# A change to a kernel

A Trainium2 kernel in raw Bass. Each change is traced through the code before it is run; then its result is given, and at the end why.

## The inputs

From the reference program:

~~~python
kernel_name = 'mk_pixart_resid_d4_seqx_r8_9f5b7a'
~~~

The reference program's inputs, by name, type and shape:

~~~text
x: float32 [2, 512, 128]
cond_1024: float32 [2, 128]
ctx_1024: float32 [2, 77, 128]
mask_BxS_bf0: bool [2, 512]
mask_BxS2_bf0: bool [2, 77]
L0_xcond_q_mu: float32 [1, 1, 128]
L0_xcond_q_logsig: float32 [1, 1, 128]
L0_xcond_lnkv_g: float32 [128]
L0_xcond_lnkv_b: float32 [128]
L0_xcond_lnq_g: float32 [128]
L0_xcond_lnq_b: float32 [128]
L0_xcond_lnm_g: float32 [128]
L0_xcond_lnm_b: float32 [128]
L0_xcond_lnp_g: float32 [128]
L0_xcond_lnp_b: float32 [128]
L0_xcond_wk: float32 [128, 128]
L0_xcond_bk: float32 [128]
L0_xcond_wv: float32 [128, 128]
L0_xcond_bv: float32 [128]
L0_xcond_wq: float32 [128, 128]
L0_xcond_bq: float32 [128]
L0_xcond_wu: float32 [128, 128]
L0_xcond_bu: float32 [128]
L0_xcond_w1: float32 [128, 128]
L0_xcond_b1: float32 [128]
L0_xcond_w2: float32 [128, 128]
L0_xcond_b2: float32 [128]
L0_ffn_gate_w: float32 [8, 128]
L0_ffn_experts_gate_up: float32 [8, 352, 128]
L0_ffn_experts_down: float32 [8, 128, 176]
L0_ffn_shared_gate_w: float32 [352, 128]
L0_ffn_shared_up_w: float32 [352, 128]
L0_ffn_shared_down_w: float32 [128, 352]
L0_ffn_shared_expert_gate_w: float32 [1, 128]
L1_xcond_W_att: float32 [256, 128]
L1_xcond_V_att: float32 [128, 1]
L1_xcond_Wi: float32 [256, 384]
L1_xcond_Uh: float32 [128, 384]
L1_xcond_b: float32 [384]
L1_ffn_router_w: float32 [128, 16]
L1_ffn_expert_bias: float32 [16]
L1_ffn_shared_w1: float32 [1, 128, 512]
L1_ffn_shared_w2: float32 [1, 128, 512]
L1_ffn_shared_w3: float32 [1, 512, 128]
L1_ffn_routed_w1: float32 [16, 128, 128]
L1_ffn_routed_w2: float32 [16, 128, 128]
L1_ffn_routed_w3: float32 [16, 128, 128]
L2_xcond_attn1_wq: float32 [128, 1024]
L2_xcond_attn1_wk: float32 [128, 1024]
L2_xcond_attn1_wv: float32 [128, 1024]
L2_xcond_attn1_wo: float32 [1024, 128]
L2_xcond_attn1_bo: float32 [128]
L2_xcond_attn2_wq: float32 [128, 1024]
L2_xcond_attn2_wk: float32 [128, 1024]
L2_xcond_attn2_wv: float32 [128, 1024]
L2_xcond_attn2_wo: float32 [1024, 128]
L2_xcond_attn2_bo: float32 [128]
L2_xcond_ff_w1: float32 [128, 1024]
L2_xcond_ff_b1: float32 [1024]
L2_xcond_ff_w2: float32 [512, 128]
L2_xcond_ff_b2: float32 [128]
L2_xcond_norm1_w: float32 [128, 256]
L2_xcond_norm1_b: float32 [256]
L2_xcond_norm2_w: float32 [128, 256]
L2_xcond_norm2_b: float32 [256]
L2_xcond_norm3_w: float32 [128, 256]
L2_xcond_norm3_b: float32 [256]
L2_ffn_fast_b: float32 [16, 16]
L2_ffn_w_fc: float32 [512, 128]
L2_ffn_w_proj: float32 [128, 512]
L2_ffn_u: float32 [512, 16]
L2_ffn_v: float32 [16, 128]
L2_ffn_gate: float32 []
L3_xcond_n1_w: float32 [6, 256, 128]
L3_xcond_n1_b: float32 [6, 256]
L3_xcond_n2_w: float32 [6, 256, 128]
L3_xcond_n2_b: float32 [6, 256]
L3_xcond_n3_w: float32 [6, 256, 128]
L3_xcond_n3_b: float32 [6, 256]
L3_xcond_qkv_w: float32 [6, 384, 128]
L3_xcond_so_w: float32 [6, 128, 128]
L3_xcond_cq_w: float32 [6, 128, 128]
L3_xcond_ck_w: float32 [6, 128, 128]
L3_xcond_cv_w: float32 [6, 128, 128]
L3_xcond_co_w: float32 [6, 128, 128]
L3_xcond_f1_w: float32 [6, 512, 128]
L3_xcond_f1_b: float32 [6, 512]
L3_xcond_f2_w: float32 [6, 128, 512]
L3_xcond_f2_b: float32 [6, 128]
L3_ffn_g1: float32 [128]
L3_ffn_g2: float32 [128]
L3_ffn_Wq: float32 [128, 128]
L3_ffn_Wkc: float32 [32, 128]
L3_ffn_Wvc: float32 [32, 128]
L3_ffn_Wo: float32 [128, 128]
L3_ffn_Wr: float32 [8, 128]
L3_ffn_expert_bias: float32 [8]
L3_ffn_sW1: float32 [128, 128]
L3_ffn_sW2: float32 [128, 128]
L3_ffn_sW3: float32 [128, 128]
L3_ffn_eW1: float32 [8, 128, 128]
L3_ffn_eW2: float32 [8, 128, 128]
L3_ffn_eW3: float32 [8, 128, 128]
~~~

## The kernel

This version passes the check below. Parts that the changes do not touch are left out, as marked.

~~~python
import concourse.bass as bass
from concourse import mybir
from contextlib import ExitStack
import math
import numpy as np
F32 = mybir.dt.float32
BF16 = mybir.dt.bfloat16
U8 = mybir.dt.uint8
ALU = mybir.AluOpType
ACT = mybir.ActivationFunctionType
AX = mybir.AxisListType.X
AXY = mybir.AxisListType.XY
B, T, D, S = 2, 512, 128, 77
NT = B * T
P = 128
TT = T // P
NTT = NT // P
# ... lines 18 to 25 left out
class Steps:
    def __init__(self, k, stage, lanes, lead=0, **steps):
        self.sems, self.place, self.size, self.lead, self.lanes = {}, {}, {}, lead, lanes
        for engine, names in steps.items():
            names = names.split()
            self.size[engine] = len(names)
            for lane in range(lanes):
                self.sems[engine, lane] = k.semaphore(f"{stage}_{engine}_{lane}")
            for i, name in enumerate(names):
                assert name not in self.place, name
                self.place[name] = (engine, i)
    def sem(self, name, lane=0):
        return self.sems[self.place[name][0], lane], 1
    def at(self, name, lane=0, round=0):
        engine, i = self.place[name]
        return self.sems[engine, lane], round * self.size[engine] + (i + 1 + self.lead * self.size[engine])
    def prime(self, eng, engine):
        for lane in range(self.lanes):
            eng.sem_inc(self.sems[engine, lane], self.lead * self.size[engine])
class Core:
    def __init__(self, nc, ctx, dram, layout):
        def sb(name, shape, dt=F32):
            return ctx.enter_context(nc.sbuf_tensor(name, shape, dt))
# ... lines 49 to 52 left out
        self.cond = sb("condT", [P, B])
# ... lines 54 to 56 left out
        self.ident = sb("ident", [P, P])
# ... lines 58 to 62 left out
        self.ps = ctx.enter_context(nc.psum_tensor("ps", [P, 8, 512], F32))
        self.signals = []
    def semaphore(self, name):
        self.signals.append(self.nc.alloc_semaphore(name))
        return self.signals[-1]
# ... lines 68 to 73 left out
    def weights(self, ctx, pack):
        rows = self.layout[pack]
        whole = ctx.enter_context(self.nc.sbuf_tensor("w_" + pack, [P, sum(n for _, _, n in rows)], F32))
        parts, at = {}, 0
# ... lines 78 to 83 left out
def center_pe(k, pe, st, name, src, width, banks, ready, weights=None):
# ... lines 85 to 88 left out
def variance_pe(k, pe, st, name, width, banks, sq=None, rnd=0):
# ... lines 90 to 94 left out
def square_act(k, act, st, name, width, banks, sq=None, rnd=0, shift=0.0):
# ... lines 96 to 100 left out
def rstd_act(k, act, st, name, width, banks, rstd=None, rnd=0):
# ... lines 102 to 109 left out
def norm_dve(k, dve, st, name, dst, width, banks, rstd=None, rnd=0, shift=None):
# ... lines 111 to 120 left out
def ln_pe(k, pe, st, name, src, width, banks, lanes, ready, rnd=0):
# ... lines 122 to 129 left out
def ln_act(k, act, st, name, width, banks, lanes, rnd=0):
# ... lines 131 to 142 left out
def ln_dve(k, dve, st, name, src, dst, width, banks, lanes, rnd=0, affine=None):
# ... lines 144 to 156 left out
def setup_stage(k, packs):
    nc = k.nc
    with ExitStack() as ctx:
        made = k.semaphore("constants_made")
        landed = k.semaphore("inputs_landed")
        block = ctx.enter_context(nc.Block())
        @block.sync
        def _(sp):
            sp.dma_start(k.x[:], k.dram["x"]).then_inc(landed, 16)
            sp.dma_start(k.ctxT[:], k.dram["ctx"]).then_inc(landed, 16)
            sp.dma_start(k.cond[:], k.dram["cond"]).then_inc(landed, 16)
# ... lines 168 to 171 left out
        def _(pool):
            nc.gpsimd.memset(k.ident[:], 0.0).then_inc(made, 1)
            nc.gpsimd.memset(k.mean_w[:], 1.0 / D).then_inc(made, 1)
# ... lines 175 to 180 left out
            nc.gpsimd.tensor_tensor(k.center[:], k.ident[:], k.mean_w[:], ALU.subtract).then_inc(made, 1)
# ... lines 182 to 197 left out
def store_stage(k, out):
    nc = k.nc
    with ExitStack() as ctx:
        stored = k.semaphore("result_stored")
# ... lines 202 to 206 left out
def slots_stage(k, w):
    nc, ps = k.nc, k.ps
    ROUNDS = 3
    SCALE = math.sqrt(D)
    with ExitStack() as ctx:
        def sb(name, shape, dt=F32):
            return ctx.enter_context(nc.sbuf_tensor("s0_" + name, shape, dt))
# ... lines 214 to 217 left out
        identb, ones3 = sb("identb", [P, P], BF16), sb("ones3", [P, T], BF16)
# ... lines 219 to 221 left out
        top, ssum = sb("top", [P, B]), sb("ssum", [P, B])
# ... lines 223 to 226 left out
        pre = Steps(k, "s0pre", 2,
                    pe="x.cent c.cent x.var c.var key val wqk cc vw ct", act="x.sq c.sq x.ln x.rstd c.ln c.rstd",
                    dve="x.norm c.norm c.affine kT vT kraw kk cs hi rest mid3 rest2 lo vws slots crow xb")
        st = Steps(k, "s0", 2,
                   pe="q.cent q.var logit colsum upd m.cent m.var w1 w2 p.cent p.var",
                   act="q.sq q.ln q.rstd e cs.ln cs.inv m.sq m.ln m.rstd gelu p.sq p.ln p.rstd",
                   dve="q.norm top inv attn updn mid m.norm w2o p.norm slots")
        end = k.semaphore("s0_added")
        block = ctx.enter_context(nc.Block())
        @block.gpsimd
        def _(pool):
            nc.gpsimd.memset(ones3[:], 1.0).then_inc(*one.sem("ones3"))
            nc.gpsimd.tensor_copy(identb[:], k.ident[:]).then_inc(*one.sem("identb"))
            pool.wait_ge(*one.at("identb"))
        @block.tensor
        def _(pe):
# ... lines 243 to 255 left out
            for r in range(ROUNDS):
# ... lines 257 to 269 left out
                if r == 0:
# ... lines 271 to 274 left out
                    for c in range(B):
                        pe.wait_ge(*pre.at("cs", c))
                        M(ps[0:S, 2 + 4 * c, 0:D], vT[:, c], w["wu"], start=True, stop=True).then_inc(*pre.sem("vw", c))
                    pe.wait_ge(*one.at("identb"))
                    for c in range(B):
                        pe.wait_ge(*pre.at("vws", c))
                        M(ps[0:3, 2 + 4 * c, 0:S], c3[0:S, c], identb[0:S, 0:S], start=True, stop=True).then_inc(*pre.sem("ct", c))
# ... lines 282 to 303 left out
        def _(act):
            A = nc.scalar.activation
            nc.scalar.preload_act_table_set("natural_log_exp_and_others")
            A(sig[:], w["q_logsig"], ACT.Exp).then_inc(*one.sem("sig"))
# ... lines 308 to 312 left out
            for r in range(ROUNDS):
                square_act(k, act, st, "q", T, QB, rnd=r, shift=cb[:, min(r, 1):min(r, 1) + 1])
                rstd_act(k, act, st, "q", T, QB, rnd=r)
                for c in range(B):
                    act.wait_ge(*st.at("top", c, r))
                    A(e[0:S, c], ps[0:S, 2 + 4 * c], ACT.Exp, bias=top[0:S, c:c + 1], accum_out=ssum[0:S, c:c + 1])\
                        .then_inc(*st.sem("e", c))
                for c in range(B):
                    act.wait_ge(*st.at("colsum", c, r))
                    A(rsum[:, c], ps[:, 3 + 4 * c], ACT.Ln).then_inc(*st.sem("cs.ln", c))
                    act.wait_ge(*st.at("cs.ln", c, r))
                    A(rsum[:, c], rsum[:, c], ACT.Exp, scale=-1.0).then_inc(*st.sem("cs.inv", c))
# ... lines 325 to 327 left out
                for c in range(B):
                    act.wait_ge(*st.at("w1", c, r))
                    A(hid[:, c], ps[:, 1 + 4 * c], ACT.Gelu, bias=b1p[:, 0:1]).then_inc(*st.sem("gelu", c))
# ... lines 331 to 334 left out
        def _(dve):
# ... lines 336 to 346 left out
            V.tensor_tensor(base[:], k.cond[:], w["b2"].broadcast_to([P, B]), ALU.add).then_inc(*one.sem("base"))
# ... lines 348 to 366 left out
            for c in range(B):
                rest = cs[0:S, c:c + 1]
                dve.wait_ge(*pre.at("cs", c))
                V.tensor_copy(c3[0:S, c, 0:1], rest).then_inc(*pre.sem("hi", c))
                dve.wait_ge(*pre.at("hi", c))
                V.tensor_tensor(rest, rest, c3[0:S, c, 0:1], ALU.subtract).then_inc(*pre.sem("rest", c))
                dve.wait_ge(*pre.at("rest", c))
                V.tensor_copy(c3[0:S, c, 1:2], rest).then_inc(*pre.sem("mid3", c))
                dve.wait_ge(*pre.at("mid3", c))
                V.tensor_tensor(rest, rest, c3[0:S, c, 1:2], ALU.subtract).then_inc(*pre.sem("rest2", c))
                dve.wait_ge(*pre.at("rest2", c))
                V.tensor_copy(c3[0:S, c, 2:3], rest).then_inc(*pre.sem("lo", c))
            for c in range(B):
                dve.wait_ge(*pre.at("vw", c))
                dve.wait_ge(*pre.at("lo", c))
                V.tensor_copy(vw[0:S, c], ps[0:S, 2 + 4 * c, 0:D]).then_inc(*pre.sem("vws", c))
# ... lines 383 to 387 left out
            for r in range(ROUNDS):
                norm_dve(k, dve, st, "q", lambda c: y[:, c], T, QB, rnd=r, shift=cb[:, min(r, 1):min(r, 1) + 1])
                for c in range(B):
                    dve.wait_ge(*st.at("logit", c, r))
                    V.tensor_reduce(top[0:S, c:c + 1], ps[0:S, 2 + 4 * c], AX, ALU.max, negate=True).then_inc(*st.sem("top", c))
# ... lines 393 to 422 left out
def norm_stage(k, label, dst=None, gains=None, w=None, b=None):
    nc, ps = k.nc, k.ps
    dst = k.xn if dst is None else dst
    BANKS = ((0, 2), (4, 6))
    with ExitStack() as ctx:
        st = Steps(k, label, 2, pe=LNC_PE.format("x"), act=LN_ACT.format("x"), dve=LNC_DVE.format("x"))
# ... lines 429 to 445 left out
        def _(dve):
            norm_dve(k, dve, st, "x", lambda c: dst[:, c], T, BANKS)
            if n:
                dve.wait_ge(*ga.at("emb"))
                nc.vector.tensor_tensor(gains[:], ps[:, 1, 0:n * B].rearrange("p (j b) -> p j b", b=B),
                                        b.unsqueeze(2).broadcast_to([P, n, B]), ALU.add).then_inc(*ga.sem("bias"))
                dve.wait_ge(*ga.at("bias"))
# ... lines 453 to 457 left out
class Experts:
    def __init__(self, k, ctx, label, dram):
# ... lines 460 to 463 left out
        self.landed = [k.semaphore(f"{label}_experts_landed{i}") for i in range(len(self.parts))]
# ... lines 465 to 469 left out
def moe_stage(k, label, kind, E, I, n_shared, experts, w):
    nc, ps = k.nc, k.ps
    N = E + n_shared
# ... lines 473 to 475 left out
    with ExitStack() as ctx:
        def sb(name, shape, dt=F32):
            return ctx.enter_context(nc.sbuf_tensor(f"{label}_{name}", shape, dt))
        logit, sel, eq, pick1, pick2 = (sb(n, [P, NTT, E]) for n in ("logit", "sel", "eq", "pick1", "pick2"))
        gate, rest = sb("gate", [P, NTT, N]), sb("rest", [P, NTT, N])
# ... lines 481 to 486 left out
        identb = sb("identb", [P, P], BF16)
# ... lines 488 to 498 left out
        th = sb("th", [P, 3, T])
        h, bg = sb("h", [P, NR, T]), sb("bg", [P, 3, T])
        st = Steps(k, label, 1, pe=" ".join(f"g{u} u{u}" for u in range(NU)), act=" ".join(f"t{u}" for u in range(NU)))
# ... lines 502 to 505 left out
        filled = k.semaphore(f"{label}_filled")
        turned = k.semaphore(f"{label}_turned")
        rows_in = k.semaphore(f"{label}_rows_in")
        ended = k.semaphore(f"{label}_ended")
# ... lines 510 to 551 left out
        def _(act):
# ... lines 553 to 558 left out
            if kind == "sigmoid":
                act.wait_ge(*rt.at("logits"))
                nc.scalar.activation(logit[:], lg[:, :, 0:E], ACT.Tanh, scale=0.5).then_inc(*rt.sem("prob"))
# ... lines 562 to 564 left out
            if kind == "scores":
                nc.scalar.activation(sg[:], lg[:, :, E], ACT.Tanh, scale=0.5).then_inc(*rt.sem("shared_tanh"))
            for u in range(NU + LAG):
# ... lines 568 to 580 left out
                nc.scalar.activation(th[:, u % 3], ps[:, GB[u % 2]], ACT.Tanh, scale=0.5).then_inc(*st.sem(f"t{u}"))
# ... lines 582 to 584 left out
        def _(pool):
            G = nc.gpsimd
            G.tensor_copy(identb[:], k.ident[:]).then_inc(filled, 1)
            G.tensor_tensor(third[:], k.ident[0:NG, 0:N], k.ident[0:NG, N:2 * N], ALU.add).then_inc(filled, 1)
            pool.wait_ge(filled, 2)
            G.tensor_tensor(third[:], third[:], k.ident[0:NG, 2 * N:3 * N], ALU.add).then_inc(filled, 1)
# ... lines 591 to 593 left out
            if N * I < cuts * P:
                G.memset(take[:, N * I:], 0.0).then_inc(filled, 1)
# ... lines 596 to 598 left out
            for u in range(NU):
                pool.wait_ge(*ac.at(f"c{u}"))
                pool.wait_ge(*fr.at(f"p{u}"))
                G.tensor_tensor(h[:, u % NR], h[:, u % NR], bg[:, u % 3], ALU.mult).then_inc(*dn.sem(f"h{u}"))
        @block.vector
        def _(dve):
# ... lines 605 to 607 left out
            def wide(a):
                return a[:].unsqueeze(2).broadcast_to([P, NTT, E])
            def over_tokens(a):
                return a.unsqueeze(1).broadcast_to([P, NTT, E])
            def silu(u):
# ... lines 613 to 615 left out
                V.scalar_tensor_tensor(out=h[:, u % NR], in0=th[:, u % 3], scalar=1.0, in1=ps[:, GB[u % 2]], op0=ALU.add, op1=ALU.mult)\
# ... lines 617 to 629 left out
            def pick_best(name, top, pick):
                step(name + ".max", V.tensor_reduce(top[:], sel[:], AX, ALU.max))
                step(name + ".eq", V.tensor_tensor(eq[:], sel[:], wide(top), ALU.is_equal))
                step(name + ".rank", V.tensor_tensor(eq[:], eq[:], over_tokens(w["rank"]), ALU.mult))
                step(name + ".first", V.tensor_reduce(first[:], eq[:], AX, ALU.max))
                step(name + ".pick", V.tensor_tensor(pick[:], eq[:], wide(first), ALU.is_equal))
            if kind == "sigmoid":
                dve.wait_ge(*rt.at("prob"))
                step("score", V.tensor_scalar(logit[:], logit[:], 0.5, 0.5, ALU.mult, ALU.add))
                step("sel", V.tensor_tensor(sel[:], logit[:], over_tokens(w["bias"]), ALU.add))
            else:
                dve.wait_ge(*rt.at("logits"))
                if kind == "renorm":
                    step("lg", V.tensor_tensor(logit[:], lg[:, :, 0:E], over_tokens(w["bias"]), ALU.add))
                else:
                    step("lg", V.tensor_copy(logit[:], lg[:, :, 0:E]))
                step("max", V.tensor_reduce(top1[:], logit[:], AX, ALU.max))
                step("sub", V.tensor_tensor(logit[:], logit[:], wide(top1), ALU.subtract))
                dve.wait_ge(*rt.at("prob"))
                step("sum", V.tensor_reduce(tot[:], logit[:], AX, ALU.add))
                step("inv", V.reciprocal(tot[:], tot[:]))
                step("score", V.tensor_tensor(logit[:], logit[:], wide(tot), ALU.mult))
# ... lines 652 to 655 left out
            if kind == "renorm":
                step("gap", V.tensor_tensor(first[:], top2[:], top1[:], ALU.subtract))
# ... lines 658 to 662 left out
                step("g2", V.tensor_tensor(pick2[:], pick2[:], wide(top2), ALU.mult))
                step("gates", V.tensor_tensor(gate[:, :, 0:E], pick1[:], pick2[:], ALU.add))
            else:
                step("both", V.tensor_tensor(pick1[:], pick1[:], pick2[:], ALU.add))
                step("gates", V.tensor_tensor(gate[:, :, 0:E], pick1[:], logit[:], ALU.mult))
            if kind == "scores":
                dve.wait_ge(*rt.at("shared_tanh"))
                step("shared", V.tensor_scalar(gate[:, :, E:N], sg[:].unsqueeze(2).broadcast_to([P, NTT, n_shared]),
                                               0.5, 0.5, ALU.mult, ALU.add))
            else:
                step("shared", V.memset(gate[:, :, E:N], 1.0))
            step("p0", V.tensor_copy(parts[:, :, 0], gate[:]))
            step("r0", V.tensor_tensor(rest[:], gate[:], parts[:, :, 0], ALU.subtract))
            step("p1", V.tensor_copy(parts[:, :, 1], rest[:]))
            step("p2", V.tensor_tensor(parts[:, :, 2], rest[:], parts[:, :, 1], ALU.subtract))
            for u in range(taken[1], NU):
                silu(u)
                times_up(u)
            for c in range(B):
                dve.wait_ge(*down.at(f"y{NU - B + c}"))
                V.tensor_tensor(k.x[:, c], k.x[:, c], ps[:, YB[c]], ALU.add).then_inc(ended, 1)
            dve.wait_ge(ended, 2)
def gru_stage(k, w):
    nc, ps = k.nc, k.ps
# ... lines 687 to 721 stand in the diff
                for c in range(B):
                    nc.tensor.matmul(ps[:, 4 * c, 0:S], w["att_e"], k.ctxT[:, c], start=True, stop=True).then_inc(*pre.sem("encp", c))
                for g in range(3):
                    for c in range(B):
                        if g:
                            pe.wait_ge(*pre.at(f"c{g - 1}_s", c))
                        nc.tensor.matmul(ps[:, 4 * c + 1, 0:S], w["wic"][:, g * D:(g + 1) * D], k.ctxT[:, c],
                                         start=True, stop=True).then_inc(*pre.sem(f"c{g}", c))
                for g in range(3):
                    for c in range(B):
                        if g >= 2:
                            pe.wait_ge(*ev.at(("ax" if c else "gx") + str(g - 2)))
                        nc.tensor.matmul(ps[:, 4 * c + 2 + g % 2], w["wix"][:, g * D:(g + 1) * D], k.xn[:, c],
                                         start=True, stop=True).then_inc(*pre.sem(f"g{g}", c))
                pe.wait_ge(*pre.at("encp_s", 0))
                pe.wait_ge(*ev.at("identb"))
                for i in range(12):
                    nc.tensor.matmul(ps[:, 0], identb[:], warm[:], start=True, stop=True)
            @block.scalar
            def _(act):
# ... lines 742 to 758 stand in the diff
                for c in range(B):
                    dve.wait_ge(*pre.at("encp", c))
                    V.tensor_copy(encp[:, c], ps[:, 4 * c, 0:S]).then_inc(*pre.sem("encp_s", c))
                for g in range(3):
                    for c in range(B):
                        dve.wait_ge(*pre.at(f"c{g}", c))
# ... lines 765 to 826 stand in the diff
                def tanh(c, t):
# ... lines 828 to 833 stand in the diff
                def candidate(c, t):
                    act.wait_ge(*st.at("zr", c, t))
# ... lines 836 to 842 stand in the diff
                    if t:
                        candidate(1, t - 1)
                    exp(0, t)
                    tanh(1, t)
                    candidate(0, t)
                    exp(1, t)
                candidate(1, T - 1)
            @block.vector
            def _(dve):
                V = nc.vector
                def weigh(name, g, c):
                    V.scalar_tensor_tensor(out=used[:, c, g], in0=encg[:, g, c], scalar=1.0, in1=e[:, c], op0=ALU.mult, op1=ALU.mult,
                                           accum_out=mac[:, c, g:g + 1]).then_inc(*st.sem(name, c))
                def fma(name, c, out, a, scalar, b):
# ... lines 857 to 881 stand in the diff
                    top(0, t)
                    if t:
                        update(1, t - 1)
                    mix(0, t)
                    top(1, t)
# ... lines 887 to 920 stand in the diff
    PAIRS4 = H4 // 2
    with ExitStack() as ctx:
        def sb(name, shape, dt=F32):
            return ctx.enter_context(nc.sbuf_tensor(f"{label}_{name}", shape, dt))
        q, key = sb("q", [P, B, T]), sb("k", [P, B, T])
        v = sb("v", [P, B, TT, DK4])
        ncol, nb, row = sb("ncol", [P, B, TT, H4]), sb("nb", [P, B, TT, H4, DK4], BF16), sb("row", [P, B, T], BF16)
        identb, onesb = sb("identb", [P, P], BF16), sb("onesb", [P, P], BF16)
        ex = sb("ex", [P, TT, PAIRS4, 2, T])
        inv, o = sb("inv", [P, B, T]), sb("o", [P, B, T])
        added = sb("added", [P, B, PAIRS4, 2, T])
        SUMS, TOTALS = 6, 7
        order = [("a", 0, t) for t in range(TT)] + [("th", 0, 0)]
        for t in range(TT):
            order += [("b", 0, t), ("a", 1, t)] + ([("v", 0, t - 1)] if t else [])
        order += [("v", 0, TT - 1), ("th", 1, 0), ("tot", 0, 0), ("b", 1, 0), ("w", 0, 0)]
        for t in range(1, TT):
            order += [("b", 1, t), ("v", 1, t - 1)]
        order += [("v", 1, TT - 1), ("tot", 1, 0), ("w", 1, 0)]
        two = [(t, p) for t in range(TT) for p in range(PAIRS4)]
        names = " ".join
        pe_steps = names(names(f"{what}{c}.{t}.{p}" for p in range(PAIRS4)) if what in "ab" else f"{what}{c}.{t}" for what, c, t in order)
        st = Steps(k, label, 1, pe="q0 k0 v0 q1 k1 v1 " + pe_steps,
                   act="qc0 qc1 " + names(names(f"e{c}.{t}.{p}" for t, p in two) + f" ln{c} inv{c}" for c in range(B)),
# ... lines 945 to 948 left out
        for what, c, t in order:
            if what in "ab":
                uses += [(what, c, t, p) for p in range(PAIRS4)]
            elif what in ("th", "w"):
                uses.append((what, c, t, 0))
        turn = {use: i for i, use in enumerate(uses)}
        def bank(what, c, t=0, p=0):
            return 2 * (turn[what, c, t, p] % 3)
        def readers(what, c, t=0, p=0):
# ... lines 958 to 960 left out
            return ({"a": f"m{pc}.{pt}.{pp}", "b": f"e{pc}.{pt}.{pp}", "th": f"rc{pc}", "w": f"res{pc}"}[past],)
        filled = k.semaphore(f"{label}_filled")
        block = ctx.enter_context(nc.Block())
        def head(h):
            return slice(DK4 * h, DK4 * h + DK4)
        @block.gpsimd
        def _(pool):
            nc.gpsimd.memset(nb[:], 0.0).then_inc(filled, 1)
            nc.gpsimd.memset(onesb[:], 1.0).then_inc(filled, 1)
            nc.gpsimd.tensor_copy(identb[:], k.ident[:]).then_inc(filled, 1)
            pool.wait_ge(filled, 3)
        @block.tensor
        def _(pe):
# ... lines 974 to 981 left out
            for what, c, t in order:
                if what in ("a", "b"):
# ... lines 984 to 988 left out
                    tile = slice(t * P, (t + 1) * P)
# ... lines 990 to 1000 left out
                    if what == "b":
                        for p in range(PAIRS4):
                            for i in range(2):
                                d, at = slice(DK4 * (2 * p + i), DK4 * (2 * p + i) + 2), bank(what, c, t, p) + i
                                mm = M(ps[:, at], onesb[d], row[d, c], start=False, stop=True, tile_position=(DK4 * (2 * p + i), 0))
                            mm.then_inc(*st.sem(f"b{c}.{t}.{p}"))
                elif what == "th":
# ... lines 1008 to 1013 left out
                    mm.then_inc(*st.sem(f"th{c}.0"))
                elif what == "v":
# ... lines 1016 to 1019 left out
                    for p in range(PAIRS4):
                        pe.wait_ge(*st.at(f"e{c}.{t}.{p}"))
                        for i in range(2):
                            mm = M(ps[head(2 * p + i), SUMS], v[:, c, t], ex[:, t, p, i], start=(t == 0), stop=(t == TT - 1),
                                   skip_group_check=True)
# ... lines 1025 to 1038 left out
        def _(act):
            A = nc.scalar.activation
            for c in range(B):
                act.wait_ge(*st.at(f"q{c}"))
                A(q[:, c], ps[:, 2 * c], ACT.Copy).then_inc(*st.sem(f"qc{c}"))
            for c in range(B):
                for t, p in two:
# ... lines 1046 to 1050 left out
                    A(ex[:, t, p], ps[:, at:at + 2], ACT.Exp, scale=SCALE).then_inc(*st.sem(f"e{c}.{t}.{p}"))
                act.wait_ge(*st.at(f"tot{c}.0"))
                A(inv[:, c], ps[:, TOTALS], ACT.Ln).then_inc(*st.sem(f"ln{c}"))
                act.wait_ge(*st.at(f"ln{c}"))
                A(inv[:, c], inv[:, c], ACT.Exp, scale=-1.0).then_inc(*st.sem(f"inv{c}"))
        @block.vector
        def _(dve):
# ... lines 1058 to 1064 left out
            def maxima(c):
# ... lines 1066 to 1077 left out
                V.tensor_tensor(nb[:, c, :, :, 1], ncol[:, c], nb[:, c, :, :, 0], ALU.subtract).then_inc(*st.sem(f"lo{c}"))
                dve.wait_ge(*st.at(f"th{c}.0"))
                V.tensor_copy(row[:, c], ps[:, bank("th", c)]).then_inc(*st.sem(f"rc{c}"))
# ... lines 1081 to 1098 left out
def add_stage(k, label, dst, src):
    nc = k.nc
    with ExitStack() as ctx:
        added = k.semaphore(f"{label}_added")
# ... lines 1103 to 1107 left out
def transformer2_stage(k, w):
    nc, ps = k.nc, k.ps
# ... lines 1110 to 1127 left out
    with ExitStack() as ctx:
        def sb(name, shape, dt=F32):
            return ctx.enter_context(nc.sbuf_tensor("t2_" + name, shape, dt))
# ... lines 1131 to 1133 left out
        center, identb = sb("center", [P, P]), sb("identb", [P, P], BF16)
# ... lines 1135 to 1147 left out
        KW, NKT, BIAS = {"s": P, "x": S}, {"s": TT, "x": 1}, {"s": w["attn1_bo"], "x": w["attn2_bo"]}
# ... lines 1149 to 1165 left out
        st = Steps(k, "t2", 1, pe=lane_steps("pe"), act=lane_steps("act"), dve=lane_steps("dve"))
        def done(part, of, u, n=0):
            return st.at(f"{of}.{part}{u}.{n}")
        def signal(part, of, u, n=0):
            return st.sem(f"{of}.{part}{u}.{n}")
# ... lines 1171 to 1176 left out
        place, earlier, until, holder = {}, {}, [-1e9] * 5, [None] * 5
        for what, of, u, n in program("pe"):
# ... lines 1179 to 1181 left out
            size, reader, part, rn = use
# ... lines 1183 to 1197 left out
        filled = k.semaphore("t2_filled")
        landed = [k.semaphore(f"t2_landed{i}") for i in range(3)]
# ... lines 1200 to 1209 left out
        def _(pe):
            M = nc.tensor.matmul
            for what, of, u, n in program("pe"):
# ... lines 1213 to 1251 left out
                elif what == "th":
# ... lines 1253 to 1255 left out
                    mm.then_inc(*signal("th", of, u))
# ... lines 1257 to 1274 left out
                elif what == "v":
                    kw, last = KW[of], NKT[of] - 1
# ... lines 1277 to 1301 left out
                else:
                    pe.wait_ge(*done("fu", of, u, n))
                    M(ps[:, place["fo", of, u, 0]], w["ff_w2"][:, n * D:(n + 1) * D], fu[:, u, n], start=(n == 0), stop=(n == NB - 1),
                      skip_group_check=True).then_inc(*signal("fo", of, u, n))
        @block.scalar
        def _(act):
            A = nc.scalar.activation
            table = None
            for what, of, u, n in program("act"):
# ... lines 1311 to 1318 left out
                if what == "sq":
                    act.wait_ge(*done("mean", of, u))
                    A(k.sq[:, u], ps[:, place["mean", of, u, 0]], ACT.Square).then_inc(*signal("sq", of, u))
                elif what == "rstd":
                    act.wait_ge(*done("var", of, u))
                    A(k.rstd[:, u], ps[:, place["var", of, u, 0]], ACT.Ln, bias=k.eps[:, 0:1]).then_inc(*signal("ln", of, u))
                    act.wait_ge(*done("ln", of, u))
                    A(k.rstd[:, u], k.rstd[:, u], ACT.Exp, scale=-0.5).then_inc(*signal("rstd", of, u))
                elif what in ("kc", "qc", "vc"):
                    part = what[0] + "p"
                    act.wait_ge(*done(part, of, u))
# ... lines 1330 to 1333 left out
                    A(dst, src.rearrange("p (t n) -> p t n", t=TT) if what == "vc" else src, ACT.Copy).then_inc(*signal(what, of, u))
                elif what == "e":
# ... lines 1336 to 1342 left out
                    A(ex[0:kw, slot[of, u, n]], ps[0:kw, at:at + 2], ACT.Exp, scale=SCALE).then_inc(*signal("e", of, u, n))
                elif what == "inv":
# ... lines 1345 to 1350 left out
                    A(inv[:], ps[:, TOTALS], ACT.Ln).then_inc(*signal("lnsum", of, u))
                    act.wait_ge(*done("lnsum", of, u))
                    A(inv[:], inv[:], ACT.Exp, scale=-1.0).then_inc(*signal("inv", of, u))
                else:
                    act.wait_ge(*done("fg", of, u, n))
                    A(gl[:, u, n], ps[:, place["fg", of, u, n]], ACT.Gelu, bias=w["ff_b1"][:, NB + n:NB + n + 1]).then_inc(*signal("g", of, u, n))
        @block.vector
        def _(dve):
            V = nc.vector
            V.tensor_copy(identb[:], k.ident[:]).then_inc(filled, 1)
            V.tensor_tensor(center[:], k.ident[:], k.mean_w[:], ALU.subtract).then_inc(filled, 1)
            V.tensor_tensor(pick[:], k.ident[0:4, 0:2], k.ident[0:4, 2:4], ALU.add).then_inc(filled, 1)
            dve.wait_ge(filled, 3)
            for h in range(2):
                fill = V.tensor_scalar(sel[:, h], k.ones[0:4, :], pick[:, h:h + 1], None, ALU.mult)
            fill.then_inc(filled, 1)
            for what, of, u, n in program("dve"):
# ... lines 1368 to 1375 left out
                elif what in ("kc", "vc"):
                    kw, part = KW[of], what[0] + "p"
                    dve.wait_ge(*done(part, of, u))
# ... lines 1379 to 1385 left out
                elif what == "m":
                    at = place["a", of, u, n]
                    dve.wait_ge(*done("a", of, u, n))
                    if of == "s":
                        V.tensor_reduce(ncol[of][:, r, n], ps[:, at:at + 2], AX, ALU.max, negate=True).then_inc(*signal("m", of, u, n))
# ... lines 1391 to 1394 left out
                elif what == "hl":
# ... lines 1396 to 1398 left out
                    V.tensor_tensor(nb[of][:, r, :, 2:4], ncol[of][:, r], nb[of][:, r, :, 0:2], ALU.subtract).then_inc(*signal("lo", of, u))
                elif what == "rc":
                    dve.wait_ge(*done("th", of, u))
                    V.tensor_copy(row[of][:, r], ps[0:4, place["th", of, u, 0]]).then_inc(*signal("rc", of, u))
# ... lines 1403 to 1439 left out
class Stacks:
    def __init__(self, k, ctx):
        def sb(name, shape, dt=F32):
            return ctx.enter_context(k.nc.sbuf_tensor("t6_" + name, shape, dt))
# ... lines 1444 to 1447 left out
        self.center, self.identb = sb("center", [P, P]), sb("identb", [P, P], BF16)
def ternary_stage(k, w, stacks):
    nc, ps = k.nc, k.ps
# ... lines 1451 to 1453 left out
    G = len(groups)
    NG = 6 * NL3
    with ExitStack() as ctx:
        def sb(name, shape, dt=F32):
            return ctx.enter_context(nc.sbuf_tensor("t5_" + name, shape, dt))
        absw, wq = sb("absw", [P, HID5]), sb("wq", [P, G, HID5])
        asum, scale, inv = sb("asum", [P, G]), sb("scale", [P, G]), sb("inv", [P, G])
# ... lines 1461 to 1470 left out
        st = Steps(k, "t5", 2, pe="v b h0 h1 h2 h3 out", act="relu0 relu1 relu2 relu3",
                   dve="vs bs sq0 sq1 sq2 sq3 res")
        norms_in, masks_in, masks_made, rows_in = (k.semaphore("t6_" + n) for n in ("norms_in", "masks_in", "masks_made", "rows_in"))
        zeroed, consts = k.semaphore("t6_zeroed"), k.semaphore("t6_consts")
# ... lines 1475 to 1492 left out
        def _(pool):
# ... lines 1494 to 1505 left out
            nc.gpsimd.tensor_copy(stacks.identb[:], k.ident[:]).then_inc(consts, 1)
            nc.gpsimd.tensor_tensor(stacks.center[:], k.ident[:], k.mean_w[:], ALU.subtract).then_inc(consts, 1)
# ... lines 1508 to 1521 left out
        def _(dve):
            V = nc.vector
            def ternary(g):
# ... lines 1525 to 1532 left out
                V.tensor_tensor(q, q, a, ALU.subtract).then_inc(*prep.sem(f"q{g}"))
# ... lines 1534 to 1544 left out
            V.tensor_scalar(scale[:], scale[:], 1e-5, None, ALU.max).then_inc(*prep.sem("scale"))
# ... lines 1546 to 1627 left out
def transformer3_stage(k, w, stacks):
    nc, ps = k.nc, k.ps
    SCALE = 1.0 / math.sqrt(DH3)
    G = H3 // 4
# ... lines 1632 to 1746 left out
    with ExitStack() as ctx:
        def sb(name, shape, dt=F32):
            return ctx.enter_context(nc.sbuf_tensor("t6_" + name, shape, dt))
        gains, qst, kst, kxt, va, vx, center, identb = (stacks.gains, stacks.qst, stacks.kst, stacks.kxt, stacks.va, stacks.vx,
# ... lines 1751 to 1759 left out
        part = sb("part", [P, B, 2, 3, T], BF16)
# ... lines 1761 to 1768 left out
        NKT = {"s": TT, "x": 1}
# ... lines 1770 to 1791 left out
        st = Steps(k, "t6", 2, pe=lane_steps("pe"), act=lane_steps("act"), dve=lane_steps("dve"), pool=lane_steps("pool"))
# ... lines 1793 to 1799 left out
        place, earlier, until, holder = {}, {}, [-1e9] * 6, [None] * 6
# ... lines 1801 to 1817 left out
        def bank(what, pf, c, l, n=0):
# ... lines 1819 to 1892 left out
        def _(pe):
            M = nc.tensor.matmul
            for item in program("pe"):
# ... lines 1896 to 1986 left out
                else:
                    pe.wait_ge(*st.at(f"fg{n}", c, l))
                    M(ps[:, bank("fo", "f", c, l)], wf[:, l % 2, DFF3 + n * D:DFF3 + (n + 1) * D], hid[:, n], start=(n == 0), stop=(n == NB - 1),
                      skip_group_check=True).then_inc(*st.sem(f"ffo{n}", c))
        @block.scalar
        def _(act):
            A = nc.scalar.activation
# ... lines 1994 to 2046 left out
        def _(dve):
            V = nc.vector
            split = {"s": None, "x": None}
# ... lines 2050 to 2135 left out
    nc, ps = k.nc, k.ps
    with ExitStack() as ctx:
        e = ctx.enter_context(nc.sbuf_tensor(label + "_eps", [P, 1], F32))
        st = Steps(k, label, 2, pe="ms", act="sq ln rstd", dve="out", pool="eps")
# ... lines 2140 to 2273 left out
        at = 0
# ... lines 2275 to 2327 left out
~~~

## The check

Each version is built for the chip and then run in the instruction-level simulator with its race detector on. The run must end, and the outputs must be finite and agree with the reference within bounds. A version can fail by a data race, a semaphore race, a deadlock, NaN or inf, wrong values, a read of memory that it has not written, or a refusal by the build. The simulator fills memory that was never written with NaN and refuses most reads of bytes that still belong to an earlier tile.

## Change 1, to the kernel above

~~~diff
--- before.py
+++ after.py
@@ -687,35 +687,27 @@
     with ExitStack() as ctx:
         def sb(name, shape, dt=F32):
             return ctx.enter_context(nc.sbuf_tensor("g_" + name, shape, dt))
-        gx = sb("gx", [P, B, T, 3])
+        gx = sb("gx", [P, B, 3, T])
         encp = sb("encp", [P, B, S])
         encg = sb("encg", [P, 3, B, S])
         identb = sb("identb", [P, P], BF16)
-        gxs = sb("gxs", [P, 3, B, T, 3], BF16)
-        encs = sb("encs", [P, 3, B, S], BF16)
+        zero = sb("zero", [P, 1])
         uhh = sb("uhh", [P, D])
         vrep = sb("vrep", [P, P])
-        h = [sb(f"h{i}", [P, B]) for i in range(2)]
+        vrepb = sb("vrepb", [P, P], BF16)
+        hist = sb("hist", [P, B, T + 1])
+        dh = [sb(f"dh{i}", [P, B]) for i in range(2)]
         th, e = sb("th", [P, B, S]), sb("e", [P, B, S])
         used = sb("used", [P, B, 3, S])
         ntop, esum, sinv = sb("ntop", [P, B]), sb("esum", [P, B]), sb("sinv", [P, B])
         mac = sb("mac", [P, B, 3])
         zr, tzr = sb("zr", [P, B, 2]), sb("tzr", [P, B, 2])
         hin, hh = sb("hin", [P, B]), sb("hh", [P, B])
-        z1, omz, zh = sb("z1", [P, B]), sb("omz", [P, B]), sb("zh", [P, B])
+        omz = sb("omz", [P, B])
         warm = sb("warm", [P, T], BF16)
-        SLICE, SPLIT = 16, 5
-        sliced = k.semaphore("g_sliced")
-        def split_slice(eng, i, j):
-            at = slice(i * SLICE, (i + 1) * SLICE)
-            rest, part = gx[:, :, at], gxs[:, j // 2, :, at]
-            if j % 2:
-                return eng.tensor_tensor(rest, rest, part, ALU.subtract)
-            return eng.tensor_copy(part, rest)
         with ExitStack() as pctx:
             pre = Steps(k, "gpre", 2, pe="encp c0 c1 c2 g0 g1 g2", dve="encp_s c0_s c1_s c2_s")
-            ev = Steps(k, "gev", 1, dve="gx0 gx1 gx2", act="ax0 ax1 ax2", pool="h0 warm identb uhh vrep0 vrep1")
-            split = k.semaphore("g_split")
+            ev = Steps(k, "gev", 1, dve="gx0 gx1 gx2", act="ax0 ax1 ax2", pool="h0 warm identb uhh vrep0 vrep1 vrepb zero")
             block = pctx.enter_context(nc.Block())
             @block.tensor
             def _(pe):
@@ -742,17 +734,21 @@
                 nc.scalar.preload_act_table(ACT.Tanh)
                 for g in range(3):
                     act.wait_ge(*pre.at(f"g{g}", 1))
-                    nc.scalar.activation(gx[:, 1, :, g], ps[:, 6 + g % 2], ACT.Identity, bias=w["bi"][:, g:g + 1])\
+                    nc.scalar.activation(gx[:, 1, g], ps[:, 6 + g % 2], ACT.Identity, bias=w["bi"][:, g:g + 1])\
                         .then_inc(*ev.sem(f"ax{g}"))
+                act.wait_ge(*ev.at("ax2"))
             @block.gpsimd
             def _(pool):
-                nc.gpsimd.tensor_copy(h[0][:], k.cond[:]).then_inc(*ev.sem("h0"))
+                nc.gpsimd.tensor_copy(hist[:, :, 0], k.cond[:]).then_inc(*ev.sem("h0"))
                 nc.gpsimd.memset(warm[:], 1.0).then_inc(*ev.sem("warm"))
                 nc.gpsimd.tensor_copy(identb[:], k.ident[:]).then_inc(*ev.sem("identb"))
                 nc.gpsimd.tensor_scalar(uhh[:], w["uh"][:, 2 * D:3 * D], 0.5, None, ALU.mult).then_inc(*ev.sem("uhh"))
                 for c in range(B):
                     nc.gpsimd.tensor_copy(vrep[:, 64 * c:64 * c + 64], w["v"].broadcast_to([P, 64])).then_inc(*ev.sem(f"vrep{c}"))
                 pool.wait_ge(*ev.at("vrep1"))
+                nc.gpsimd.tensor_copy(vrepb[:], vrep[:]).then_inc(*ev.sem("vrepb"))
+                nc.gpsimd.memset(zero[:], 0.0).then_inc(*ev.sem("zero"))
+                pool.wait_ge(*ev.at("zero"))
             @block.vector
             def _(dve):
                 V = nc.vector
@@ -765,62 +761,56 @@
                         V.tensor_copy(encg[:, g, c], ps[:, 4 * c + 1, 0:S]).then_inc(*pre.sem(f"c{g}_s", c))
                 for g in range(3):
                     dve.wait_ge(*pre.at(f"g{g}", 0))
-                    V.tensor_scalar(gx[:, 0, :, g], ps[:, 2 + g % 2], w["bi"][:, g:g + 1], None, ALU.add).then_inc(*ev.sem(f"gx{g}"))
-                dve.wait_ge(*pre.at("encp_s", B - 1))
-                for i in range(3):
-                    V.tensor_copy(encs[:, i], encp[:]).then_inc(split, 1)
-                    dve.wait_ge(split, 2 * i + 1)
-                    if i < 2:
-                        V.tensor_tensor(encp[:], encp[:], encs[:, i], ALU.subtract).then_inc(split, 1)
-                        dve.wait_ge(split, 2 * i + 2)
+                    V.tensor_scalar(gx[:, 0, g], ps[:, 2 + g % 2], w["bi"][:, g:g + 1], None, ALU.add).then_inc(*ev.sem(f"gx{g}"))
                 dve.wait_ge(*ev.at("gx2"))
-                dve.wait_ge(*ev.at("ax2"))
-                for j in range(SPLIT):
-                    split_slice(V, 0, j).then_inc(sliced, 1)
-                    dve.wait_ge(sliced, j + 1)
-        att = [ps[:, 3 * c, 0:S] for c in range(B)]
-        score = [ps[:, 3 * c + 1, 0:S] for c in range(B)]
-        G = [ps[:, 3 * c + 2, 0:3 * P].rearrange("p (g n) -> p g n", n=P) for c in range(B)]
-        st = Steps(k, "g", 2, pe="att score gates", act="tanh exp tzr cand",
-                   dve="top sinv r z hm zr in h", pool="z1 omz zh saved")
+        SPAN = P
+        att = [ps[:, 4 * c, 0:S] for c in range(B)]
+        score = [ps[:, 4 * c + 1, 0:S] for c in range(B)]
+        rough = [ps[:, 4 * c + 3, 0:S] for c in range(B)]
+        upper = [th[:, c].bitcast(BF16).rearrange("p (s h) -> p s h", h=2)[:, :, 1] for c in range(B)]
+        gates = [ps[:, 4 * c + 2, 0:3 * SPAN].rearrange("p (g n) -> p g n", n=SPAN) for c in range(B)]
+        plain = [ps[:, 4 * c + 2, 3 * SPAN:3 * SPAN + 1] for c in range(B)]
+        st = Steps(k, "g", 2, pe="att rough score gates", act="tanh exp tzr cand",
+                   dve="top sinv r z zr hm in dh", pool="omz h")
+        summed = k.semaphore("g_summed")
         with nc.Block() as block:
             @block.tensor
             def _(pe):
                 M = nc.tensor.matmul
-                def open_att(c):
-                    for i in range(3):
-                        M(att[c], identb[:], encs[:, i, c], start=(i == 0), stop=False, skip_group_check=True)
+                def moved(c, t, n):
+                    a = hist[:, c, t:t + 1] if t % SPAN == 0 else dh[t % 2][:, c:c + 1]
+                    return a.broadcast_to([P, n])
                 def attend(c, t):
-                    if t:
-                        pe.wait_ge(*st.at("h", c, t - 1))
-                    M(att[c], w["att_h"], h[t % 2][:, c:c + 1].broadcast_to([P, S]), start=False, stop=True,
-                      skip_group_check=True).then_inc(*st.sem("att", c))
-                def recur(c, t, g, weights, last=False):
-                    return M(G[c][:, g], weights, h[t % 2][:, c:c + 1].broadcast_to([P, P]), start=False, stop=last,
+                    if t % SPAN == 0:
+                        if t:
+                            pe.wait_ge(*st.at("h", c, t - 1))
+                        M(att[c], k.ident[:], encp[:, c], start=True, stop=False, skip_group_check=True)
+                    else:
+                        pe.wait_ge(*st.at("dh", c, t - 1))
+                    M(att[c], w["att_h"], moved(c, t, S), start=False, stop=True, skip_group_check=True).then_inc(*st.sem("att", c))
+                def fill(c, t):
+                    for g in range(3):
+                        M(gates[c][:, g], k.ident[:], gx[:, c, g, t:t + SPAN], start=(g == 0), stop=False, skip_group_check=True)
+                    M(plain[c], k.ident[:], zero[:], start=False, stop=False, skip_group_check=True)
+                def recur(c, t, g):
+                    return M(gates[c][:, g], w["uh"][:, g * D:(g + 1) * D], moved(c, t, SPAN), start=False, stop=False,
                              skip_group_check=True)
-                def open_gates(c, t):
-                    if t and t % SLICE == 0 and c == 0:
-                        pe.wait_ge(sliced, SPLIT * (t // SLICE + 1))
-                    for i in range(3):
-                        M(G[c][:, :, 0], identb[:], gxs[:, i, c, t:t + 1].rearrange("p o g -> p (o g)"),
-                          start=(i == 0), stop=False, skip_group_check=True)
-                    recur(c, t, 1, w["uh"][:, D:2 * D])
-                def close_gates(c, t):
-                    recur(c, t, 0, w["uh"][:, 0:D])
-                    recur(c, t, 2, uhh[:], last=True).then_inc(*st.sem("gates", c))
+                def recur_candidate(c, t):
+                    M(ps[:, 4 * c + 2, 2 * SPAN:3 * SPAN + 1], uhh[:], moved(c, t, SPAN + 1), start=False, stop=True,
+                      skip_group_check=True).then_inc(*st.sem("gates", c))
                 def scores(c, t):
                     pe.wait_ge(*st.at("tanh", c, t))
-                    M(score[c], vrep[:], th[:, c], start=True, stop=True).then_inc(*st.sem("score", c))
-                for c in range(B):
-                    open_att(c)
+                    M(rough[c], vrepb[:], upper[c], start=True, stop=True, skip_group_check=True).then_inc(*st.sem("rough", c))
+                    M(score[c], vrep[:], th[:, c], start=True, stop=True, skip_group_check=True).then_inc(*st.sem("score", c))
                 for t in range(T):
                     for c in range(B):
                         attend(c, t)
-                        open_gates(c, t)
+                        if t % SPAN == 0:
+                            fill(c, t)
+                        recur(c, t, 1)
+                        recur(c, t, 0)
                         scores(c, t)
-                        close_gates(c, t)
-                        if t + 1 < T:
-                            open_att(c)
+                        recur_candidate(c, t)
             @block.scalar
             def _(act):
                 A = nc.scalar.activation
@@ -828,6 +818,7 @@
                     act.wait_ge(*st.at("att", c, t))
                     A(th[:, c], att[c], ACT.Tanh).then_inc(*st.sem("tanh", c))
                 def exp(c, t):
+                    act.wait_ge(*st.at("score", c, t))
                     act.wait_ge(*st.at("top", c, t))
                     A(e[:, c], score[c], ACT.Exp, bias=ntop[:, c:c + 1], accum_out=esum[:, c:c + 1])\
                         .then_inc(*st.sem("exp", c))
@@ -836,7 +827,7 @@
                     A(tzr[:, c], zr[:, c], ACT.Tanh, scale=0.5).then_inc(*st.sem("tzr", c))
                     act.wait_ge(*st.at("in", c, t))
                     act.wait_ge(*st.at("tzr", c, t))
-                    A(hh[:, c:c + 1], G[c][:, 2, 1:2], ACT.Tanh, bias=hin[:, c:c + 1], scale=tzr[:, c, 1:2])\
+                    A(hh[:, c:c + 1], plain[c], ACT.Tanh, bias=hin[:, c:c + 1], scale=tzr[:, c, 1:2])\
                         .then_inc(*st.sem("cand", c))
                 for t in range(T):
                     tanh(0, t)
@@ -857,25 +848,26 @@
                     V.scalar_tensor_tensor(out=out, in0=a, scalar=scalar, in1=b, op0=ALU.mult, op1=ALU.add)\
                         .then_inc(*st.sem(name, c))
                 def top(c, t):
-                    dve.wait_ge(*st.at("score", c, t))
-                    V.tensor_reduce(ntop[:, c:c + 1], score[c], AX, ALU.max, negate=True).then_inc(*st.sem("top", c))
+                    dve.wait_ge(*st.at("rough", c, t))
+                    V.tensor_reduce(ntop[:, c:c + 1], rough[c], AX, ALU.max, negate=True).then_inc(*st.sem("top", c))
                 def mix(c, t):
                     dve.wait_ge(*st.at("exp", c, t))
                     V.reciprocal(sinv[:, c:c + 1], esum[:, c:c + 1]).then_inc(*st.sem("sinv", c))
                     weigh("r", 1, c)
                     weigh("z", 0, c)
-                    weigh("hm", 2, c)
                     dve.wait_ge(*st.at("gates", c, t))
                     dve.wait_ge(*st.at("z", c, t))
-                    fma("zr", c, zr[:, c], mac[:, c, 0:2], sinv[:, c:c + 1], G[c][:, 0:2, 0])
+                    fma("zr", c, zr[:, c], mac[:, c, 0:2], sinv[:, c:c + 1], gates[c][:, 0:2, t % SPAN])
+                    weigh("hm", 2, c)
                     dve.wait_ge(*st.at("hm", c, t))
-                    fma("in", c, hin[:, c:c + 1], mac[:, c, 2:3], sinv[:, c:c + 1], G[c][:, 2, 0:1])
+                    fma("in", c, hin[:, c:c + 1], mac[:, c, 2:3], sinv[:, c:c + 1], gates[c][:, 2, t % SPAN:t % SPAN + 1])
                 def update(c, t):
-                    if t >= 2:
-                        dve.wait_ge(*st.at("saved", c, t - 2))
-                    dve.wait_ge(*st.at("zh", c, t))
+                    if t:
+                        dve.wait_ge(*st.at("h", c, t - 1))
+                    dve.wait_ge(*st.at("omz", c, t))
                     dve.wait_ge(*st.at("cand", c, t))
-                    fma("h", c, h[1 - t % 2][:, c:c + 1], hh[:, c:c + 1], omz[:, c:c + 1], zh[:, c:c + 1])
+                    V.scalar_tensor_tensor(out=dh[1 - t % 2][:, c:c + 1], in0=hh[:, c:c + 1], scalar=hist[:, c, t:t + 1],
+                                           in1=omz[:, c:c + 1], op0=ALU.subtract, op1=ALU.mult).then_inc(*st.sem("dh", c))
                 for t in range(T):
                     if t:
                         mix(1, t - 1)
@@ -887,34 +879,25 @@
                     update(0, t)
                 mix(1, T - 1)
                 update(1, T - 1)
+                for c in range(B):
+                    dve.wait_ge(*st.at("h", c, T - 1))
+                    V.tensor_tensor(k.x[:, c], k.x[:, c], hist[:, c, 1:T + 1], ALU.add).then_inc(summed, 1)
+                dve.wait_ge(summed, B)
             @block.gpsimd
             def _(pool):
-                def factors(c, t):
+                def factor(c, t):
                     pool.wait_ge(*st.at("tzr", c, t))
-                    nc.gpsimd.tensor_scalar(z1[:, c:c + 1], tzr[:, c, 0:1], 0.5, 0.5, ALU.mult, ALU.add).then_inc(*st.sem("z1", c))
                     nc.gpsimd.tensor_scalar(omz[:, c:c + 1], tzr[:, c, 0:1], -0.5, 0.5, ALU.mult, ALU.add).then_inc(*st.sem("omz", c))
-                    pool.wait_ge(*st.at("z1", c, t))
-                    nc.gpsimd.tensor_tensor(zh[:, c:c + 1], z1[:, c:c + 1], h[t % 2][:, c:c + 1], ALU.mult).then_inc(*st.sem("zh", c))
-                def save(c, t):
-                    pool.wait_ge(*st.at("h", c, t))
-                    at = k.x[:, c, t:t + 1]
-                    nc.gpsimd.tensor_tensor(at, at, h[1 - t % 2][:, c:c + 1], ALU.add).then_inc(*st.sem("saved", c))
-                def split_next(t):
-                    i, j = t // SLICE + 1, t % SLICE // 2
-                    if i < T // SLICE and t % 2 == 0 and j < SPLIT:
-                        if j:
-                            pool.wait_ge(sliced, SPLIT * i + j)
-                        split_slice(nc.gpsimd, i, j).then_inc(sliced, 1)
+                def advance(c, t):
+                    pool.wait_ge(*st.at("dh", c, t))
+                    nc.gpsimd.tensor_tensor(hist[:, c, t + 1:t + 2], hist[:, c, t:t + 1], dh[1 - t % 2][:, c:c + 1], ALU.add)\
+                        .then_inc(*st.sem("h", c))
                 for t in range(T):
                     for c in range(B):
-                        if t:
-                            save(c, t - 1)
-                        factors(c, t)
-                    split_next(t)
+                        factor(c, t)
+                        advance(c, t)
                 for c in range(B):
-                    save(c, T - 1)
-                for c in range(B):
-                    pool.wait_ge(*st.at("saved", c, T - 1))
+                    pool.wait_ge(*st.at("h", c, T - 1))
 def shared_attention(k, label, src, w):
     nc, ps = k.nc, k.ps
     SCALE = 1.0 / math.sqrt(DK4)
~~~

### Trace

1. Hunks in order.
- Buffers: `gx` becomes `[P, B, 3, T]`. `gxs`, `encs`, `h`, `z1`, `zh` and the slicing helper go. `zero`, `vrepb`, `hist` `[P, B, T+1]` and `dh` (two `[P, B]`) come. `ev` gains `vrepb zero`, and `split` goes.
- First block: ACT writes `gx[:, 1, g]` and waits on `ax2`. Pool writes `hist[:, :, 0]`, `vrepb` and `zero`. DVE loses its splitting.
- Second block setup: banks become 4c (att), 4c+1 (score), 4c+2 (gates, plain) and 4c+3 (rough). The step lists change and `summed` is added.
- PE: gates are filled once per 128 steps and then accumulate `dh`.
- ACT: `exp` also waits on `score`, and the candidate reads `plain[c]`.
- DVE: `top` reads `rough`, `hm` moves after `zr`, `update` writes `dh`, and a final sum goes into `k.x`.
- Pool: `omz` and `h` only.

2. Space. `gxs` alone was 3·2·512·3·2 = 18432 bytes per partition. `hist` is 2·513·4 = 4104, and the other new tensors are a few hundred. The total falls.

3. Do the step counts match the increment order? Pool in the first block issues h0, warm, identb, uhh, vrep0, vrep1, vrepb, zero, which is the list. In the loop, per lane:
- PE does att, rough, score, gates.
- ACT does tanh, exp, tzr, cand.
- DVE does top, sinv, r, z, zr, hm, in, then `dh`.
- Pool does omz, h.
All match. No name repeats, so the assertion in `Steps` holds.

4. Are the new inputs written before the second block? `vrepb` follows `pool.wait_ge(*ev.at("vrep1"))`, and the wait on `zero` (count 8) covers every Pool write. `act.wait_ge(*ev.at("ax2"))` and the wait on `gx2` cover both halves of `gx`. The splitting block took with it a wait on `encp_s` of lane 1. That copy precedes `gx2` on DVE, whose queue the Trainium skill's PSUM page calls strict FIFO, so the `gx2` wait stands behind it. `hist` column 0 is covered too.

5. Does the accumulator hold the right sum? At t=0, `fill` issues g=0 with `start=True`, which clears the bits of the whole 2 KiB bank. g=1, g=2 and `plain` find clear bits and overwrite. Columns are 0–127, 128–255, 256–383 and 384, all inside 512. The bank holds no other group.
- t=0: `moved` gives `hist[:, c, 0]`, so all gate columns gain U·h0.
- t=1: it gives `dh[1]`, which update(0) wrote as `dh[1 - 0]`. The columns hold U·(h0+dh0) = U·h1, and column 1 is read with gx at time 1.
- t=127: column 127 is read.
- t=128: `hist[:, c, 128]` and a fresh fill.
- t=511: column 127 of the fourth fill.
`recur_candidate` covers 256:385, so `plain` holds 0.5·U·h without gx, as the scale `tzr` needs. Attention restarts the same way in bank 4c. The hardware allows reads between accumulations when synchronised, by that PSUM page.

6. The state formula. `dh` = (hh − h)·omz, with omz = 0.5 − 0.5·tzr = 1 − z, and Pool adds it to `hist[t]`. That equals (1−z)·hh + z·h. Rounding over 128 fp32 additions is small, and the refill bounds it.

7. Is `rough` a legal and sufficient maximum? `upper` is index 1 of each little-endian bf16 pair, the truncated top half. Both matmul operands are bf16, and a start 2 bytes into a word is element-aligned. The subtracted value differs slightly from the true maximum, but `e` and `esum` use the same bias, so the ratio is unchanged and no overflow follows. Whether `bitcast` exists on this object is not shown in the printed lines.

8. Bank collisions, one by one.
- 4c+2: DVE reads after `gates`, ACT after `in`. PE next writes it after `attend` at t+1, which waits on `dh(c,t)`. DVE's `dh` waited on `cand`, so both readers are done. At t=128 the wait is on `h(c,127)`, which Pool raises after `dh`.
- 4c+1: `exp` waits on `score`. The next score follows `dh(c,t)`, behind exp.
- 4c+3: `top` waits on `rough`, while the score then being written is in another bank. The next rough is behind `dh`.
- 4c: tanh(t) precedes the scores, hence `dh`.
Every bank therefore changes owner under a semaphore.

9. Can `dh` be overwritten early? update(0) writes `dh[1]`; PE at t=1 and Pool's advance(0) read it. update(2) writes `dh[1]` again. It waits on `h(c,1)`, past advance(0), and mix(2) has waited for gates(2), issued after PE's t=1 reads. Closed.

10. Is `hist` ordered? update(t) reads column t after `dve.wait_ge(*st.at("h", c, t - 1))`. advance(t) reads the same column after `dh(c,t)`, and that implies h(t−1) had completed, so Pool's read after its own write is ordered through DVE. `omz(t+1)` needs tzr(t+1), downstream of dh(t), so DVE's read has ended.

11. Other scratch. `hm` now writes after `zr`, and `in` waits on `hm`. `e` is rewritten by exp(t+1) only after top(t+1), whose count lies above hm and in of round t. `th` is rewritten after att(t+1), behind score(t). `hin` and `hh` turn over behind `cand` and `dh`.

12. Is there a cycle? At a middle t, DVE does mix(1,t−1), top(0,t), update(1,t−1), mix(0,t), top(1,t), update(0,t).
- update(0,t) needs omz(0,t). Pool must first finish advance(1,t−1), needing dh(1,t−1), earlier on DVE.
- update(1,t−1) needs cand(1,t−1). ACT does it after tanh(0,t), which needs dh(0,t−1), also earlier.
- PE reaches attend(1,t) after scores(0,t), which needs only tanh(0,t). ACT issues tanh(1,t) after exp(0,t), which needs top(0,t), ahead of update(1,t−1).
Nothing loops back. At the end advance(1,511) follows update(1,511), and only then does DVE wait on `h`.

13. Final sum. Columns 1..512 are all written, `h(c,511)` is waited for per lane, and `summed` reaches B = 2 by DVE alone. Pool no longer touches `k.x`. The stale names `h`, `G`, `z1`, `zh`, `saved` have no remaining use in the printed lines.

14. Operand rules. `zr` and `in` take one PSUM tensor each, beside SBUF `mac` and `sinv`. Pool touches only SBUF. The fp32 pairs `k.ident`/`encp`, `k.ident`/`gx` and `uhh`/`dh` match in dtype, and the widest output is 129 columns.

15. Weighing. No certain or possible fault was found. The riskiest new access is the long-lived accumulation in bank 4c+2 while DVE and ACT read it each step; `pe.wait_ge(*st.at("dh", c, t - 1))` closes it. What remains is the unseen acceptance of the bitcast view. The forecast is that the version should pass.

Verdict before the run: it passes the check (chance of passing: 88 in 100).

### Result

The version passed the check. It also gave the right result on a Trainium2 chip.

## Why change 1 passed

A near version failed with a data race:

~~~text
PsumBankConflict: PSUM bank conflict (core 0): DVE READ(ps) and the earlier PE WRITE(ps) both use PSUM bank 1, partitions 0-31, and nothing orders them: the earlier instruction is PE instruction #269 and engine DVE is only synchronized with PE instructions through #268.
Prior Instruction I-1715 :  PE Matmult out=[dt.float32@ps_set+512:[[4096, 128], [1, 77]]] in=[dt.float32@g_th_set:[[154, 128], [1, 77]], dt.float32@g_vrep_set:[[128, 128], [1, 128]]] start_tensor_calc=True stop_tensor_calc=True tile_size=(128, 128) tile_position=(0, 0)  update:S[g_pe_0]++1
[cut]
~~~

From that version to this one:

~~~diff
--- before.py
+++ after.py
@@ -765,10 +765,10 @@
                 dve.wait_ge(*ev.at("gx2"))
         SPAN = P
-        att = [ps[:, 3 * c, 0:S] for c in range(B)]
-        score = [ps[:, 3 * c + 1, 0:S] for c in range(B)]
-        rough = [ps[:, 3 * c + 1, P:P + S] for c in range(B)]
+        att = [ps[:, 4 * c, 0:S] for c in range(B)]
+        score = [ps[:, 4 * c + 1, 0:S] for c in range(B)]
+        rough = [ps[:, 4 * c + 3, 0:S] for c in range(B)]
         upper = [th[:, c].bitcast(BF16).rearrange("p (s h) -> p s h", h=2)[:, :, 1] for c in range(B)]
-        gates = [ps[:, 3 * c + 2, 0:3 * SPAN].rearrange("p (g n) -> p g n", n=SPAN) for c in range(B)]
-        plain = [ps[:, 3 * c + 2, 3 * SPAN:3 * SPAN + 1] for c in range(B)]
+        gates = [ps[:, 4 * c + 2, 0:3 * SPAN].rearrange("p (g n) -> p g n", n=SPAN) for c in range(B)]
+        plain = [ps[:, 4 * c + 2, 3 * SPAN:3 * SPAN + 1] for c in range(B)]
         st = Steps(k, "g", 2, pe="att rough score gates", act="tanh exp tzr cand",
                    dve="top sinv r z zr hm in dh", pool="omz h")
@@ -797,5 +797,5 @@
                              skip_group_check=True)
                 def recur_candidate(c, t):
-                    M(ps[:, 3 * c + 2, 2 * SPAN:3 * SPAN + 1], uhh[:], moved(c, t, SPAN + 1), start=False, stop=True,
+                    M(ps[:, 4 * c + 2, 2 * SPAN:3 * SPAN + 1], uhh[:], moved(c, t, SPAN + 1), start=False, stop=True,
                       skip_group_check=True).then_inc(*st.sem("gates", c))
                 def scores(c, t):
@@ -895,9 +895,6 @@
                 for t in range(T):
                     for c in range(B):
-                        if t:
-                            advance(c, t - 1)
                         factor(c, t)
-                for c in range(B):
-                    advance(c, T - 1)
+                        advance(c, t)
                 for c in range(B):
                     pool.wait_ge(*st.at("h", c, T - 1))
~~~

The weak place is `top`. It waits only on `rough`, and PE issues the fp32 score matmul straight after the rough one, so DVE may read `rough[c]` while PE writes `score[c]`. This holds only because the two lie in different banks: `score` in 4c+1, that is 1 and 5, and `rough[c] = ps[:, 4 * c + 3, 0:S]`, that is 3 and 7.

The near version put `rough` at `ps[:, 3 * c + 1, P:P + S]`, in score's own bank on columns 128–204, beside score on 0–76. Its message names PE #269 writing `ps_set+512`, which is bank 1, from `g_th_set` and `g_vrep_set` in fp32: the score matmul. DVE was synchronized only through #268, likely the rough matmul, and the DVE read is likely the `tensor_reduce` in `top`.

The message counts bank and partitions, not columns. The Trainium skill's PSUM page says the same: two engines on one bank and quadrant collide even at disjoint columns. The 4c spacing gives each lane four banks, and the candidate matmul moved with it. Reuse of bank 4c+3 is ordered: `attend` waits on `dh`, which follows `top` through `exp`. `exp` has its own wait on `score`, which `top` no longer implies. The near version on a chip: not run.

The trace in hindsight. Step 8 decided it: it notes that `top` waits on `rough` while the score being written "is in another bank", the separation whose absence failed the near version. Step 15 names the accumulation in 4c+2 as riskiest; the near run shows the rough/score pair was the place that broke.

Step 5 makes one slip: "all gate columns gain U·h0". Columns 256–384 are multiplied by `uhh`, which is 0.5 times that part of `uh`, so they gain half, and the U·h1 of its t=1 line repeats the slip for those columns; the step's later 0.5·U·h for `plain` is right.

The result settles step 7's open doubt: the bitcast view was accepted and the coarse maximum kept the values within bounds, on the chip too.

To carry over. When a reader's wait is moved to an earlier matmul so that it overlaps the next one, check that the two outputs lie in different PSUM banks; disjoint columns of one bank do not separate two engines on the same quadrant.
